# A change to a kernel

A Trainium2 kernel in Tile. Each change is traced through the code before it is run; then its result is given, and at the end why.

## The inputs

The reference program's inputs, by name, type and shape:

~~~text
x: float32 [384, 1024]
src: int32 [12672]
dst: int32 [12672]
edge_type_5: int32 [12672]
edge_type_6: int32 [12672]
L0_gnn_edge_type_weights: float32 [4]
L0_gnn_wq: float32 [1024, 1024]
L0_gnn_bq: float32 [1024]
L0_gnn_wk: float32 [1024, 1024]
L0_gnn_bk: float32 [1024]
L0_gnn_wv: float32 [1024, 1024]
L0_gnn_bv: float32 [1024]
L0_gnn_wiq: float32 [1024, 1024]
L0_gnn_biq: float32 [1024]
L0_gnn_wik: float32 [1024, 1024]
L0_gnn_bik: float32 [1024]
L0_gnn_wiv: float32 [1024, 1024]
L0_gnn_biv: float32 [1024]
L0_gnn_wo: float32 [1024, 1024]
L0_gnn_bo: float32 [1024]
L1_gnn_w_in: float32 [1024, 768]
L1_gnn_b_in: float32 [768]
L1_gnn_basis: float32 [2, 4, 768, 768]
L1_gnn_comp: float32 [2, 6, 4]
L1_gnn_root: float32 [2, 768, 768]
L1_gnn_conv_bias: float32 [2, 768]
L1_gnn_bn_gamma: float32 [2, 768]
L1_gnn_bn_beta: float32 [2, 768]
L1_gnn_w_out: float32 [768, 1024]
L1_gnn_b_out: float32 [1024]
L1_gnn_ln_gamma: float32 [1024]
L1_gnn_ln_beta: float32 [1024]
~~~

## The kernel

This version passes the check below. Parts that the changes do not touch are left out, as marked.

~~~python
import math
from contextlib import ExitStack
import numpy as np
import concourse.bass as bass
import concourse.tile as tile
from concourse import mybir
from concourse._compat import with_exitstack
F32 = mybir.dt.float32
F16 = mybir.dt.float16
BF16 = mybir.dt.bfloat16
I32 = mybir.dt.int32
AF = mybir.ActivationFunctionType
ALU = mybir.AluOpType
P = 128
N = 384
NT = N // P
E = 12672
EC = E // P
D = 1024
KD = D // P
H = 16
HD = D // H
DC = 768
KC = DC // P
HC = DC // 2
HN = N // 2
R = 6
B = 4
L = 2
LN_EPS = 1e-5
BN_EPS = 1e-5
NEG = -1e30
MT = 4
PER = 27
PAD = MT * PER
PIECES = (0, 3, 6, 9, 12, 15, 18, 21, 24, PER)
MCELLS, ACELLS = N * N, N * R * N
BQ, BK, BV, BIQ, BIK, BIV, B_IN, CB, GAM, BET, NCOL = 0, 8, 16, 24, 32, 40, 48, 54, 66, 78, 90
R_BO, R_BOUT, R_LNG, R_LNB = range(4)
@with_exitstack
def gnn_kernel(ctx: ExitStack, tc: tile.TileContext, out, x, edges, chunks, cols, rows, small,
               wq, wk, wv, wiq, wik, wiv, wo, w_in, basis, root, w_out):
    nc = tc.nc
    PSUM = bass.MemoryType.PSUM
    ctx.enter_context(tc.manual_schedule(engines={mybir.EngineType.PE, mybir.EngineType.Pool, mybir.EngineType.SP,
                                                  mybir.EngineType.DVE}))
    const = ctx.enter_context(tc.tile_pool(name="const", bufs=1))
    wpool = ctx.enter_context(tc.tile_pool(name="wpool", bufs=5))
    keep = ctx.enter_context(tc.tile_pool(name="keep", bufs=1))
    tiny = ctx.enter_context(tc.tile_pool(name="tiny", bufs=4))
    tables = ctx.enter_context(tc.tile_pool(name="tables", bufs=1, space=bass.MemoryType.DRAM))
    psum = ctx.enter_context(tc.tile_pool(name="psum", bufs=1, space=PSUM))
    ring = list(range(8))
    def bank(i, name):
        return psum.tile([P, 512], F32, tag=f"bank{i}", name=name)
    def next_bank(name, among=range(8)):
        i = next(i for i in ring if i in among)
        ring.remove(i)
        ring.append(i)
        return bank(i, name)
    def wload(src, name):
        w = wpool.tile([P, *src.shape[1:]], F32, tag="w", name=name)
        nc.sync.dma_start(w, src)
        return w
    turn = [0]
    def evacuate(dst, src, bias=None, relu=False):
        turn[0] ^= 1
        if turn[0]:
            if relu:
                nc.scalar.activation(dst, src, AF.Relu, bias=0.0 if bias is None else bias)
            elif bias is not None:
                nc.scalar.activation(dst, src, AF.Identity, bias=bias)
            else:
                nc.scalar.copy(dst, src)
        elif relu:
            if bias is None:
                nc.vector.tensor_scalar(dst, src, 0.0, None, ALU.max)
            else:
                nc.vector.tensor_scalar(dst, src, bias, 0.0, ALU.add, ALU.max)
        elif bias is not None:
            nc.vector.tensor_scalar(dst, src, bias, None, ALU.add)
        else:
            nc.vector.tensor_copy(dst, src)
    x_sb = keep.tile([P, NT, D], F32, name="x_sb")
    for t in range(NT):
        nc.sync.dma_start(x_sb[:, t, :], x[t * P:(t + 1) * P, :])
    cols_sb = const.tile([P, NCOL], F32, name="cols_sb")
    nc.scalar.dma_start(cols_sb, cols)
    small_sb = const.tile([P, 52], F32, name="small_sb")
    jp = const.tile([P, P], I32, name="jp")
    nc.gpsimd.iota(jp, pattern=[[1, P]], base=0, channel_multiplier=-1)
    ident = const.tile([P, P], F32, name="ident")
    nc.vector.tensor_scalar(ident, jp, 0.0, None, ALU.is_equal)
    ones = const.tile([P, P], F32, name="ones")
    nc.gpsimd.memset(ones, 1.0)
    hT = keep.tile([P, KD, N], F32, tag="hT", name="hT")
    mask8 = keep.tile([P, NT, N], F32, tag="mask8", name="mask8")
    def row_sums(src, n=2):
        st = tiny.tile([P, 4, 6], F32, tag="st", name="st")[:, :n, :]
        for j in range(n):
            nc.vector.bn_stats(st[:, j, :], src(j))
        return st
    def row_spread(st):
        mv = tiny.tile([P, 2], F32, tag="mv", name="mv")
        nc.vector.bn_aggr(mv, st.rearrange("p a b -> p (a b)"))
        sd = tiny.tile([P, 1], F32, tag="sd", name="sd")
        nc.vector.tensor_scalar(sd, mv[:, 1:2], LN_EPS, None, ALU.add)
        nc.scalar.activation(sd, sd, AF.Sqrt)
        return mv, sd
    def spread_of_x(t):
        return row_spread(row_sums(lambda j: x_sb[:, t, j * 512:(j + 1) * 512]))
    def norm(t, h, mv, sd, parts=1):
        nc.vector.reciprocal(sd, sd)
        for cs in np.split(np.arange(D), parts):
            cs = slice(cs[0], cs[-1] + 1)
            nc.vector.tensor_scalar(h[:, cs], x_sb[:, t, cs], mv[:, 0:1], sd, ALU.subtract, ALU.mult)
    def relu_T(dst, t, h, turns=(None, None)):
        for k in range(0, KD, 4):
            ps = next_bank("ps_h")
            for j in range(4):
                nc.tensor.transpose(ps[:, j * P:(j + 1) * P], h[:, (k + j) * P:(k + j + 1) * P], ident)
            if turns[k // 4] is not None:
                turn[0] = turns[k // 4]
            evacuate(dst[:, k:k + 4, t * P:(t + 1) * P], ps.rearrange("p (k n) -> p k n", k=4), relu=True)
    mtab = [tables.tile([MCELLS + P, 1], F32, name=f"mtab{i}") for i in range(MT)]
    atab = [tables.tile([ACELLS + P, 1], F32, name=f"atab{i}") for i in range(2)]
    keys_d = tables.tile([PAD, P], I32, name="keys_d")
    def edge_steps(ep):
        nat = ep.tile([EC, 3, P], I32, name="nat")
        nc.sync.dma_start(nat, chunks)
        edges_i = ep.tile([P, 4, EC], I32, name="edges_i")
        nc.sync.dma_start(edges_i, edges)
        none = ep.tile([P, NT * N], F32, tag="V1", name="none")
        nc.gpsimd.memset(none, 8.0 * NEG)
        zero = ep.tile([P, NT * N], F32, tag="V2", name="zero")
        nc.gpsimd.memset(zero, 0.0)
        yield
        cell_n = ep.tile([EC, P], F32, name="cell_n")
        nc.vector.scalar_tensor_tensor(cell_n, nat[:, 0, :], float(N), nat[:, 1, :], ALU.mult, ALU.add)
        keys_n = ep.tile([EC, P], I32, name="keys_n")
        nc.vector.scalar_tensor_tensor(keys_n, cell_n, 8.0, nat[:, 2, :], ALU.mult, ALU.add)
        nc.gpsimd.dma_start(keys_d[:EC], keys_n)
        own = ep.tile([P, 2, PAD], F32, name="own")
        sr = ep.tile([P, EC], F32, name="sr")
        key = ep.tile([P, EC], F32, name="key")
        nc.vector.scalar_tensor_tensor(own[:, 0, :EC], edges_i[:, 0, :], float(N), edges_i[:, 1, :], ALU.mult, ALU.add)
        nc.vector.scalar_tensor_tensor(key, own[:, 0, :EC], 8.0, edges_i[:, 3, :], ALU.mult, ALU.add)
        nc.vector.scalar_tensor_tensor(sr, edges_i[:, 0, :], float(R), edges_i[:, 3, :], ALU.mult, ALU.add)
        nc.vector.scalar_tensor_tensor(own[:, 1, :EC], sr, float(N), edges_i[:, 1, :], ALU.mult, ALU.add)
        part = ep.tile([P, 1], F32, name="part")
        nc.vector.tensor_scalar(part, jp[:, 0:1], -1.0, None, ALU.mult)
        away = ep.tile([P, 2, PAD], F32, name="away")
        for i, n in ((0, MCELLS), (1, ACELLS)):
            nc.vector.tensor_scalar(away[:, i, :EC], own[:, i, :EC], part, -1.0, ALU.subtract, ALU.mult)
            nc.vector.tensor_scalar(away[:, i, :EC], away[:, i, :EC], float(n), None, ALU.add)
        later = ep.tile([P, P], F32, name="later")
        nc.vector.tensor_scalar(later, jp, 0.0, None, ALU.is_gt)
        weigh = ep.tile([P, P], F32, name="weigh")
        nc.vector.tensor_scalar(weigh, later, 1023.0, 1.0, ALU.mult, ALU.add)
        nc.sync.dma_start(small_sb, small.to_broadcast([P, 52]))
        for i in range(MT):
            nc.sync.dma_start(mtab[i][:MCELLS, :].rearrange("(p f) o -> p (f o)", p=P), none)
        sp = ep.tile([P, 3, 4], F32, name="sp")
        nc.vector.scalar_tensor_tensor(sp[:, 0, :], small_sb[:, 0:4], -1.0, small_sb[:, 0:4], ALU.mult, ALU.min)
        nc.scalar.activation(sp[:, 0, :], sp[:, 0, :], AF.Exp)
        nc.vector.tensor_scalar(sp[:, 0, :], sp[:, 0, :], 1.0, None, ALU.add)
        nc.scalar.activation(sp[:, 0, :], sp[:, 0, :], AF.Ln)
        nc.vector.scalar_tensor_tensor(sp[:, 1, :], small_sb[:, 0:4], 0.0, sp[:, 0, :], ALU.max, ALU.add)
        nc.vector.tensor_scalar(sp[:, 2, :], sp[:, 1, :], 8.0, None, ALU.mult)
        code = ep.tile([P, EC], I32, name="code")
        nc.vector.tensor_scalar(code, edges_i[:, 2, :], 3.0, None, ALU.add)
        nc.vector.tensor_scalar(code, code, 3, None, ALU.bitwise_and)
        pick = ep.tile([P, EC], F32, name="pick")
        m_val = const.tile([P, EC], F32, name="m_val")
        nc.vector.tensor_scalar(m_val, code, 0.0, sp[:, 2, 0:1], ALU.is_equal, ALU.mult)
        for k in range(1, 4):
            nc.vector.tensor_scalar(pick, code, float(k), sp[:, 2, k:k + 1], ALU.is_equal, ALU.mult)
            nc.vector.tensor_tensor(m_val, m_val, pick, ALU.add)
        count = const.tile([P, 2, PAD], F32, name="count")
        at = const.tile([P, 2, PAD], I32, name="at")
        def tables_in(r):
            return MT if r < EC - (MT - 1) * PER else MT - 1
        def find_cells(p):
            r0, r1 = PIECES[p:p + 2]
            nt = tables_in(r0)
            keys, cells = [ep.tile([P, MT * 3, P], I32, tag=tag, name=tag, bufs=bufs)[:, :nt * (r1 - r0)]
                           for tag, bufs in (("keys", 3), ("cells", 1))]
            nc.sync.dma_start(keys.rearrange("p (j c) n -> p j (c n)", j=nt),
                              keys_d.rearrange("(j c) n -> j (c n)", j=MT)[None, :nt, r0 * P:r1 * P]
                              .to_broadcast([P, nt, (r1 - r0) * P]))
            nc.vector.tensor_scalar(cells, keys, 3, None, ALU.logical_shift_right)
            def rounds(v):
                return v.rearrange("p (j c) -> p j c", j=MT)[:, :nt, r0:r1]
            def find(i, row, mine, times, least):
                for n in range(nt * (r1 - r0)):
                    c = n // (r1 - r0) * PER + r0 + n % (r1 - r0)
                    same = ep.tile([P, P], F32, tag="same", name="same", bufs=2)
                    nc.vector.scalar_tensor_tensor(same, row[:, n, :], mine[:, c:c + 1], times,
                                                   ALU.is_equal, ALU.mult, accum_out=count[:, i, c:c + 1])
                off = ep.tile([P, MT, 3], F32, tag="off", name="off", bufs=2)[:, :nt, :]
                nc.vector.scalar_tensor_tensor(off, rounds(count[:, i, :]), least, rounds(away[:, i, :]),
                                               ALU.is_ge, ALU.mult)
                nc.vector.tensor_tensor(rounds(at[:, i, :]), off, rounds(own[:, i, :]), ALU.add)
            find(0, cells, own[:, 0, :], later, 1.0)
            return lambda: find(1, keys, key, weigh, 1024.0)
        def put_mask(c):
            nc.gpsimd.indirect_dma_start(mtab[c // PER][:, :], bass.IndirectOffsetOnAxis(at[:, 0, c:c + 1], 0),
                                         m_val[:, c:c + 1], None)
        def put_count():
            i, c = next(counts)
            nc.gpsimd.indirect_dma_start(atab[0 if i < 9 else i % 2][:, :],
                                         bass.IndirectOffsetOnAxis(at[:, 1, c:c + 1], 0),
                                         count[:, 1, c:c + 1], None, compute_op=ALU.add)
        def clear(i, r):
            nc.sync.dma_start(atab[i][:ACELLS, :].rearrange("(r p f) o -> r p (f o)", p=P, r=R)[r], zero)
        counts = enumerate(j * PER + r for r in range(PER) for j in range(tables_in(r)))
        def put_rounds(p):
            for r in range(*PIECES[p:p + 2]):
                for j in range(tables_in(r)):
                    put_mask(j * PER + r)
                for _ in range(r // 14):
                    put_count()
        rest = [find_cells(p) for p in range(3)]
        put_rounds(0)
        put_rounds(1)
        for find_more in rest:
            find_more()
        for step in range(2, 18):
            yield
            for i in {5: (0,), 6: (1,), 7: (2, 3), 8: (4, 5)}.get(step, (step - 4,) if 10 <= step < 16 else ()):
                clear(i // R, i % R)
            if step in (6, 8, 10, 12, 14, 16):
                find_cells(step // 2)()
            for p in {3: (2,), 9: (3,), 10: (4,), 11: (5,), 16: (6, 7), 17: (8,)}.get(step, ()):
                put_rounds(p)
        yield
        for i in range(EC - 13):
            put_count()
            if i == 1:
                V = [mask8] + [ep.tile([P, NT, N], F32, tag=f"V{j}", name=f"V{j}") for j in range(1, MT)]
                for v, tab in zip(V, mtab):
                    nc.gpsimd.dma_start(v, tab[:MCELLS, :].rearrange("(t p d) o -> p t (d o)", p=P, t=NT))
                for v in V[1:]:
                    given = ep.tile([P, NT, N], F32, tag="given", name="given")
                    nc.vector.tensor_scalar(given, v, 4.0 * NEG, None, ALU.is_gt)
                    nc.vector.copy_predicated(mask8, given.bitcast(I32), v)
                for n in range(NT):
                    blk = mask8[:, n, n * P:(n + 1) * P]
                    bare = ep.tile([P, P], F32, tag="bare", name="bare", bufs=2)
                    nc.vector.scalar_tensor_tensor(bare, blk, 4.0 * NEG, ident, ALU.is_lt, ALU.mult)
                    nc.vector.copy_predicated(blk, bare.bitcast(I32), sp[:, 2, 3:4].to_broadcast([P, P]))
    A = None
    def mix(l, r, At, bs=range(B)):
        for b in bs:
            w = small_sb[:, 4 + (l * R + r) * B + b:][:, :1]
            if r == 0:
                nc.scalar.activation(At[:, b], A[:, r], AF.Identity, scale=w)
            else:
                nc.vector.scalar_tensor_tensor(At[:, b], A[:, r], w, At[:, b], ALU.mult, ALU.add)
    sums = {}
    def add_up(r):
        sums[r] = late.tile([P, N], F32, tag="sum", name="sum", bufs=2)
        nc.gpsimd.tensor_tensor(sums[r], A[:, r, 0, :], A[:, r, 1, :], ALU.add)
        nc.gpsimd.tensor_tensor(sums[r], sums[r], A[:, r, 2, :], ALU.add)
    def add_tables(tab, *rs):
        for r in rs:
            nc.gpsimd.dma_start(A[:, r], tab[r], accum_op=ALU.add)
    def share(r):
        ps = next_bank("ps_cnt", ring[1:])
        nc.tensor.matmul(ps[:, :N], ones, sums[r], start=True, stop=True)
        rn = late.tile([P, N], F32, tag="rn", name="rn", bufs=2)
        nc.vector.tensor_scalar(rn, ps[:, :N], 1.0, None, ALU.max)
        nc.vector.reciprocal(rn, rn)
        nc.gpsimd.tensor_tensor(A[:, r], A[:, r], rn[:, None, :].to_broadcast([P, NT, N]), ALU.mult)
        if r + 2 < R:
            add_up(r + 2)
    with ExitStack() as inner:
        ap = inner.enter_context(tc.tile_pool(name="attn", bufs=2))
        def act_tile(name):
            return ap.tile([P, KD, N], F32, tag="T", name=name, bufs=4)
        def quarter(X, i, j):
            return X[:, i * 4:i * 4 + 4, j * HN:(j + 1) * HN]
        def node_sum(T, i, X, dst):
            a, b = {1: (quarter(X, 0, 1), quarter(X, 0, 0)), 2: (quarter(X, 1, 1), T.get(1)),
                    3: (quarter(X, 1, 1), quarter(X, 0, 1)), 4: (quarter(X, 1, 0), T.get(2))}[i]
            nc.vector.tensor_tensor(dst, a, b, ALU.subtract)
            T[i] = dst
        def output_sums(a, S):
            for i, x, y, op in ((0, a[1][0], a[1][1], ALU.add), (1, S[:, 0], a[0][0], ALU.subtract),
                                (2, a[0][0], a[1][0], ALU.subtract), (3, a[0][1], S[:, 1], ALU.subtract)):
                nc.vector.tensor_tensor(S[:, i], x, y, op)
            return S
        def multiply(ps, a, b, start=False):
            for k in range(4):
                nc.tensor.matmul(ps, a[:, k, :], b[:, k, :], start=start and k == 0, stop=(k == 3),
                                 skip_group_check=not start)
        def open_banks(name):
            pb, pc, pa = [next_bank(name)[:, :HN] for _ in range(3)]
            return pa, pb, pc
        def project(w, src, bias, name, on_part=None):
            dst = act_tile(name)
            for part in range(4):
                wt_ = wload(w[part], f"w_{name}")
                ps = [next_bank(f"ps_{name}") for _ in range(2)]
                cuts = (slice(0, HN), slice(HN, N)) if src is hT and part == 0 else (slice(0, N),)
                for c in cuts:
                    for o in range(2):
                        for k in range(KD):
                            nc.tensor.matmul(ps[o][:, c], wt_[:, k, o * P:(o + 1) * P], src[:, k, c],
                                             start=(k == 0 and c.start == 0), stop=(k == KD - 1 and c.stop == N),
                                             skip_group_check=True)
                for o in range(2):
                    oc = part * 2 + o
                    nc.scalar.activation(dst[:, oc, :], ps[o][:, :N], AF.Identity,
                                         bias=cols_sb[:, bias + oc:bias + oc + 1])
                if on_part:
                    on_part(part)
                fill(1)
            return dst
        def fill(n):
            for _ in range(n):
                if next(steps, "end") == "end":
                    break
        boB = ap.tile([P, D], F32, name="boB", bufs=1)
        with tc.tile_pool(name="edge", bufs=1, side="right") as ep:
            xn = ap.tile([P, NT, D], F32, tag="T", name="xn", bufs=4)
            with tc.manual_schedule(engines={mybir.EngineType.Activation}):
                def norm_on_act(t, mv, sd):
                    nc.vector.reciprocal(sd, sd)
                    off = tiny.tile([P, 1], F32, tag="off1", name="off1")
                    nc.vector.scalar_tensor_tensor(off, mv[:, 0:1], -1.0, sd, ALU.mult, ALU.mult)
                    nc.scalar.activation(xn[:, t, :], x_sb[:, t, :], AF.Identity, bias=off, scale=sd)
                half = lambda t: lambda j: x_sb[:, t, j * 512:(j + 1) * 512]
                ms0 = row_spread(row_sums(half(0)))
                st1 = row_sums(half(1))
                norm_on_act(0, *ms0)
                ms1 = row_spread(st1)
                st2 = row_sums(half(2))
                norm_on_act(1, *ms1)
                ms2 = row_spread(st2)
                relu_T(hT, 0, xn[:, 0, :], (0, 0))
                norm(2, xn[:, 2, :], *ms2, parts=2)
                relu_T(hT, 1, xn[:, 1, :], (1, 0))
                relu_T(hT, 2, xn[:, 2, :], (1, 0))
            steps = edge_steps(ep)
            q = project(wq, hT, BQ, "q")
            T = {}
            def sum_tile(i):
                return ep.tile([P, 4, HN], F32, tag=f"T{i}", name="T")
            plan = [(*i, part) for i in (("k", wk, BK), ("k2", wik, BIK), ("v", wv, BV)) for part in range(4)]
            loaded, S = [], []
            def prepare():
                name, w, _, part = plan[len(loaded)]
                wt_ = wload(w[part], f"w_{name}")
                loaded.append([[wt_[:, i * 4:i * 4 + 4, o * P:(o + 1) * P] for i in range(2)] for o in range(2)])
                S.append(output_sums(loaded[-1], ep.tile([P, 4, 4, P], F32, tag="S", name="S", bufs=2)))
            def at_the_end(part):
                if part == 3:
                    for i in (1, 2, 3, 4):
                        node_sum(T, i, hT, sum_tile(i))
                    prepare()
            q2 = project(wiq, q, BIQ, "q2", at_the_end)
            ctx.enter_context(tc.manual_schedule(engines={mybir.EngineType.Activation}))
            made = {}
            rest = lambda: None
            for n, (name, w, bias, part) in enumerate(plan):
                src = made["k"] if name == "k2" else hT
                if part == 0:
                    dst = made[name] = act_tile(name)
                if n + 1 < len(plan):
                    prepare()
                if n == 2:
                    nc.sync.dma_start(boB, rows[R_BO:R_BO + 1, :].to_broadcast([P, D]))
                if n < 10:
                    fill(1)
                a, s = loaded[n], S[n]
                pa, pb, pc = open_banks(f"ps_{name}")
                quads = [[dst[:, 2 * part + o, j * HN:(j + 1) * HN] for j in range(2)] for o in range(2)]
                bs = [cols_sb[:, bias + 2 * part + o:][:, :1] for o in range(2)]
                multiply(pa, a[0][0], quarter(src, 0, 0), True)
                multiply(pc, s[:, 0], T[1], True)
                nc.scalar.activation(quads[0][0], pa, AF.Identity, bias=bs[0])
                nc.scalar.activation(quads[1][1], pc, AF.Identity, bias=bs[1])
                rest()
                multiply(pa, s[:, 1], T[2])
                nc.scalar.activation(quads[0][1], pa, AF.Identity, bias=bs[0])
                multiply(pb, a[0][1], quarter(src, 1, 0), True)
                nc.vector.tensor_tensor(quads[0][0], quads[0][0], pb, ALU.add)
                ends = part == 3 and name != "v"
                follow = dst if name == "k" else hT
                if ends:
                    node_sum(T, 1, follow, sum_tile(1))
                multiply(pa, s[:, 2], T[3])
                nc.vector.tensor_tensor(quads[1][1], quads[1][1], pa, ALU.add)
                multiply(pc, s[:, 3], quarter(src, 1, 1))
                nc.vector.tensor_tensor(quads[0][1], quads[0][1], pc, ALU.add)
                if ends:
                    node_sum(T, 2, follow, sum_tile(2))
                    node_sum(T, 3, follow, sum_tile(3))
                def rest(pa=pa, a=a, t=T[4], out=quads[1][0], b=bs[1], follow=follow if ends else None):
                    multiply(pa, a[1][1], t)
                    nc.scalar.activation(out, pa, AF.Identity, bias=b)
                    if follow is not None:
                        node_sum(T, 4, follow, sum_tile(4))
                if name == "v" and part < NT:
                    nc.vector.tensor_tensor(x_sb[:, part, :], x_sb[:, part, :], boB, ALU.add)
            rest()
            k2, v = made["k2"], made["v"]
            v2 = ap.tile([P, NT, D], F32, tag="T", name="v2", bufs=4)
            def second_v(half, t, w):
                ps = next_bank("ps_v2", (4, 5, 6, 7))
                for k in range(KD):
                    nc.tensor.matmul(ps, v[:, k, t * P:(t + 1) * P], w[k // 4][:, k % 4, :],
                                     start=(k == 0), stop=(k == KD - 1))
                return lambda: nc.scalar.copy(v2[:, t, half * 512:(half + 1) * 512], ps)
            for half in range(2):
                w = [wload(wiv[half, j], "w_v2") for j in range(2)]
                for t in range(NT - 2 * half):
                    second_v(half, t, w)()
            fill(1000)
        late = ctx.enter_context(tc.tile_pool(name="late", bufs=1, side="right"))
        soft_stack = ExitStack()
        soft = soft_stack.enter_context(tc.tile_pool(name="soft", bufs=1, side="right"))
        At = late.tile([P, B, NT, N], F32, name="At")
        A = late.tile([P, R, NT, N], F32, tag="A", name="A")
        prA = keep.tile([P, KD, N], F32, tag="hT", name="prA")
        prB = soft.tile([P, KD, N], F32, name="prB")
# ... lines 428 to 430 left out
        STEPS = (H // 2) * NT
        def pair(g):
            return g // NT, g % NT
        def probs(g):
            i = g % 8
            return (prA if i < 4 else prB)[:, 2 * (i % 4):2 * (i % 4) + 2, :]
        score = {}
        def scores(g):
            hc, t = pair(g)
            score[g] = [bank(g % 2 * 2 + j, "ps_s") for j in range(2)]
            for j in range(2):
                ho = slice(j * HD, (j + 1) * HD)
                nc.tensor.matmul(score[g][j][:, :N], q2[ho, hc, t * P:(t + 1) * P], k2[ho, hc, :],
                                 start=True, stop=True)
        total = {}
        def exponents(g):
            t = g % NT
            total[g] = tiny.tile([P, 2], F32, tag="total", name="total")
            tops = tiny.tile([P, 2], F32, tag="top", name="top")
            s = []
            for j, ps in enumerate(score.pop(g)):
                s.append(soft.tile([P, N], F32, tag="s", name="s", bufs=4))
                nc.vector.tensor_tensor_reduce(s[j], ps[:, :N], mask8[:, t, :], -scale, 3.0e38,
                                               ALU.add, ALU.min, tops[:, j:j + 1])
            for j in range(2):
                nc.scalar.activation(probs(g)[:, j, :], s[j], AF.Exp, bias=tops[:, j:j + 1], scale=-1.0,
                                     accum_out=total[g][:, j:j + 1])
        def normalise(g):
            inv = tiny.tile([P, 2], F32, tag="inv", name="inv")
            nc.vector.reciprocal(inv, total.pop(g))
            for j in range(2):
                nc.vector.tensor_scalar(probs(g)[:, j, :], probs(g)[:, j, :], inv[:, j:j + 1], None, ALU.mult)
        def turned(g):
            return At[:, g % 4, 0:2, :]
        def turn_probs(g):
            p, m = pair(g)
            for j in range(2):
                ps = next_bank("ps_pT", (4, 5, 6))
                for t in range(NT):
                    nc.tensor.transpose(ps[:, t * P:(t + 1) * P], probs(NT * p + t)[:, j, m * P:(m + 1) * P], ident)
                (nc.scalar.copy if j else nc.vector.tensor_copy)(turned(g)[:, j, :], ps[:, :N])
        pso = {}
        def gather(g):
            p, m = pair(g)
            if m == 0:
                pso[p] = bank(7, "ps_o")
            for j in range(2):
                h = 2 * p + j
                nc.tensor.matmul(pso[p][j * HD:(j + 1) * HD, :N], v2[:, m, h * HD:(h + 1) * HD], turned(g)[:, j, :],
                                 start=(m == 0), stop=(m == NT - 1))
            if m == NT - 1:
                nc.scalar.activation(attT[:, p, :], pso.pop(p)[:, :N], AF.Identity, bias=cols_sb[:, BIV + p:BIV + p + 1])
        def multiply_o(ps, t, half, ks):
            for k in ks:
                nc.tensor.matmul(ps, attT[:, k, t * P:(t + 1) * P], w_o[half][k // 4][:, k % 4, :],
                                 start=(k == 0), stop=(k == KD - 1))
        LEAD = 5
# ... lines 488 to 500 left out
        for g in range(STEPS + 1):
# ... lines 502 to 510 left out
            if g == STEPS:
                ps_y = [next_bank("ps_y", range(7)) for _ in range(2)]
                multiply_o(ps_y[0], 0, 0, range(KD - 1))
            if g > 0:
                gather(g - 1)
            if f + 2 == STEPS:
                w_x = [act_tile("w_x") for _ in range(2)]
                for half in range(2):
                    nc.sync.dma_start(w_x[half], w_in[half])
                tabs = [tab[:ACELLS, :].rearrange("(t p r d) o -> r p t (d o)", p=P, r=R, t=NT) for tab in atab]
                w_first = [wload(basis[0, 0, part], "w_c") for part in range(3)]
                w_first += [wload(basis[0, 1, part], "w_c") for part in range(2)]
                for r in range(R):
                    nc.sync.dma_start(A[:, r], tabs[0][r])
                add_tables(tabs[1], 0, 1, 2)
                add_up(0)
                add_up(1)
                add_tables(tabs[1], 3, 4, 5)
        soft_stack.close()
        xtp = ctx.enter_context(tc.tile_pool(name="xtp", bufs=2, side="right"))
        spare = xtp.tile([P, 3, 4, HN], F32, tag="XT", name="spare")
        XT = xtp.tile([P, KC, N], F32, tag="XT", name="XT")
        T4 = keep.tile([P, 4, HN], F32, tag="mask8", name="T4")
        T = {}
        S = At.rearrange("p b t n -> p (b t n)")
        S = [S[:, i * 2048:(i + 1) * 2048].rearrange("p (i k o) -> p i k o", i=4, k=4) for i in range(2)]
        a = [[[w_x[oc // 3][:, i * 4:i * 4 + 4, oc % 3 * P:(oc % 3 + 1) * P] for i in range(2)]
              for oc in (2 * p, 2 * p + 1)] for p in range(3)]
        h2T = keep.tile([P, KD, N], F32, tag="hT", name="h2T")
        xn = ap.tile([P, NT, D], F32, tag="T", name="xn", bufs=4)
        for t in range(NT):
            last = t == NT - 1
            for half in range(2):
                hs = slice(half * 512, (half + 1) * 512)
                if last and half:
                    for j in range(2):
                        ps = next_bank("ps_y")[:, :256]
                        cs = slice(j * 256, (j + 1) * 256)
                        for k in range(KD):
                            nc.tensor.matmul(ps, attT[:, k, t * P:(t + 1) * P], w_o[1][k // 4][:, k % 4, cs],
                                             start=(k == 0), stop=(k == KD - 1))
                        add_y(512 + j * 256, ps)
                    continue
                if t:
                    ps = next_bank("ps_y")
                    multiply_o(ps, t, half, range(KD))
                else:
                    ps = ps_y[half]
                    if half == 0:
                        multiply_o(ps_y[1], 0, 1, range(KD - 1))
                    multiply_o(ps, 0, half, [KD - 1])
                if half == 0:
                    st = tiny.tile([P, 4, 6], F32, tag="st", name="st")
                def add_y(c0, ps):
                    cs = slice(c0, c0 + ps.shape[1])
                    nc.vector.tensor_tensor(x_sb[:, t, cs], ps, x_sb[:, t, cs], ALU.add)
                    for c in range(c0, cs.stop, 256):
                        nc.vector.bn_stats(st[:, c // 256, :], x_sb[:, t, c:c + 256])
                add_y(half * 512, ps)
            norm(t, xn[:, t, :], *row_spread(st), parts=2 if last else 1)
            if not last:
                output_sums(a[t], S[t])
            if t:
                relu_T(h2T, t - 1, xn[:, t - 1, :])
        banks = [open_banks("ps_x") for _ in range(2)]
        def first_products(p):
            pa, pb, _ = banks[p]
            multiply(pa, a[p][0][0], quarter(h2T, 0, 0), True)
            multiply(pb, a[p][0][1], quarter(h2T, 1, 0), True)
        first_products(0)
        relu_T(h2T, NT - 1, xn[:, NT - 1, :], (0, 1))
        first_products(1)
        for i in (1, 2, 3):
            node_sum(T, i, h2T, spare[:, i - 1])
        node_sum(T, 4, h2T, T4)
        rest = lambda: None
        for p in range(3):
            s = S[p % 2]
# ... lines 589 to 594 left out
            def add_up_quad(quad, ps):
                nc.vector.tensor_tensor(quad, quad, ps, ALU.add)
                nc.scalar.activation(quad, quad, AF.Relu)
            nc.scalar.activation(quads[0][0], pa, AF.Identity, bias=bs[0])
            add_up_quad(quads[0][0], pb)
            multiply(pc, s[:, 0], T[1], True)
            nc.scalar.activation(quads[1][1], pc, AF.Identity, bias=bs[1])
            rest()
            multiply(pa, s[:, 1], T[2])
            nc.scalar.activation(quads[0][1], pa, AF.Identity, bias=bs[0])
# ... lines 605 to 608 left out
            if p == 0:
                output_sums(a[2], S[0])
            def rest(pa=pa, x=a[p][1][1], quad=quads[1][0], b=bs[1]):
                multiply(pa, x, T[4])
                nc.scalar.activation(quad, pa, AF.Relu, bias=b)
        rest()
    with tc.tile_pool(name="conv", bufs=1) as cp:
        def block(X, n, i):
            return X.rearrange("p (c i) n -> p i c n", i=2)[:, i, :, n * P:(n + 1) * P]
        def node_sums(X):
            S = cp.tile([P, 4, 3, P], F32, tag="S", name="S")
            for i, a, b, op in ((0, block(X, 1, 0), block(X, 1, 1), ALU.add), (1, S[:, 0], block(X, 0, 0), ALU.subtract),
                                (2, block(X, 0, 0), block(X, 1, 0), ALU.subtract),
                                (3, block(X, 0, 1), S[:, 1], ALU.subtract)):
                nc.vector.tensor_tensor(S[:, i], a, b, op)
            return S
        def weight_sums(w):
            T13 = keep.tile([P, 3, 2, HC], F32, tag="hT", name="T13")
            T2 = keep.tile([P, 3, HC], F32, tag="mask8", name="T2")
            for c in range(3):
                nc.vector.tensor_tensor(T13[:, c], w[c][:, :, HC:], w[c][:, 0, :].rearrange("p (o d) -> p o d", o=2),
                                        ALU.subtract)
                nc.vector.tensor_tensor(T2[:, c], w[c][:, 1, HC:], T13[:, c, 0], ALU.subtract)
            return T13[:, :, 0], T2, T13[:, :, 1]
        def last_sums(w, T2):
            T4 = cp.tile([P, 3, HC], F32, tag="T4", name="T4")
            for c in range(3):
                nc.vector.tensor_tensor(T4[:, c], w[c][:, 1, :HC], T2[:, c], ALU.subtract)
            return T4
        w_first = [w_first[:3], w_first[3:]]
        def load_basis(l, b):
            w = w_first.pop(0) if w_first else []
            return w + [wload(basis[l, b, part], "w_c") for part in range(len(w), 3)]
        def shares(*rs):
            return lambda: [share(r) for r in rs]
        def mixes(l, r, *bs):
            return lambda: mix(l, r, At, bs)
# ... lines 646 to 655 left out
        def go_between(*site):
            between.pop(site, lambda: None)()
        S = node_sums(XT)
        w = load_basis(0, 0)
        T = weight_sums(w)
        for l in range(L):
            H_ = []
            rest = lambda: None
            for b in range(B):
                H_.append(cp.tile([P, NT, DC], F32, tag="H", name="H", bufs=4))
# ... lines 666 to 668 left out
                def times(ps, x, y, start=False):
                    for c in range(3):
                        nc.tensor.matmul(ps, x[:, c], y(c), start=start and c == 0, stop=(c == 2),
                                         skip_group_check=not start)
# ... lines 673 to 692 left out
                nc.vector.tensor_tensor(hs[1][1], hs[1][1], pa, ALU.add)
                def rest(pa=pa, X=XT, T4=T4, dst=hs[1][0]):
                    times(pa, block(X, 1, 1), lambda c: T4[:, c])
                    nc.scalar.copy(dst, pa)
                if b + 1 < B:
                    w = load_basis(l, b + 1)
                    T = weight_sums(w)
                go_between(l, b, 4)
            w = [wload(root[l, part], "w_c") for part in range(3)]
            XN = xtp.tile([P, KC, N], F32, tag="XT", name="XN")
# ... lines 703 to 711 left out
            else:
                rowsB = late.tile([P, 3, D], F32, tag="A", name="rowsB")
                for j, r in enumerate((R_BOUT, R_LNG, R_LNB)):
                    nc.scalar.dma_start(rowsB[:, j, :], rows[r:r + 1, :].to_broadcast([P, D]))
            def add_neighbours(o, bs):
                for b in bs:
                    for n in range(NT):
                        nc.tensor.matmul(pr[o], H_[b][:, n, o * P:(o + 1) * P], At[:, b, n, :],
                                         start=False, stop=(b == B - 1 and n == NT - 1))
            for o in range(KC):
                add_neighbours(o, (0, 1))
            for o in range(KC):
# ... lines 724 to 726 left out
                u = cp.tile([P, N], F32, tag="u", name="u", bufs=2)
                nc.scalar.activation(u, ps, AF.Relu, bias=cols_sb[:, CB + c:CB + c + 1])
                nc.vector.tensor_tensor(XN[:, o, :], u, XT[:, o, :], ALU.add)
                st = tiny.tile([P, 6], F32, tag="stb", name="stb")
                nc.vector.bn_stats(st, XN[:, o, :])
                mv = tiny.tile([P, 2], F32, tag="mvb", name="mvb")
                nc.vector.bn_aggr(mv, st)
                sc = tiny.tile([P, 3], F32, tag="sc", name="sc")
# ... lines 735 to 741 left out
                if o == 2 and l + 1 < L:
                    T = weight_sums(w)
            XT = XN
            if l + 1 < L:
                S = node_sums(XT)
# ... lines 747 to 749 left out
        for t in range(NT):
            hf = cp.tile([P, NT * DC], F32, tag="H", name="hf", bufs=4)[:, :D]
# ... lines 752 to 760 left out
            st = tiny.tile([P, 4, 6], F32, tag="st", name="st")
# ... lines 762 to 773 left out
def _by_outputs(w, n):
    *lead, i, o = w.shape
    w = w.reshape(*lead, i // P, P, n, o // n)
    m = len(lead)
    return w.transpose(*range(m), m + 2, m + 1, m, m + 3)
def _by_rows(w, n):
    *lead, i, o = w.shape
    w = w.reshape(*lead, n, i // P // n, P, o)
    m = len(lead)
    return w.transpose(*range(m), m, m + 2, m + 1, m + 3)
def _by_inputs(w):
    i, o = w.shape
    return w.reshape(2, i // P // 2, P, 2, o // 2).transpose(3, 0, 2, 1, 4)
def _column(v):
    return v.reshape(-1, P).T
def kernel(**inputs):
# ... lines 790 to 793 left out
    chunks = np.stack([a[k].reshape(EC, P) for k in ("src", "dst", "edge_type_6")], axis=1)
# ... lines 795 to 798 left out
    small = np.concatenate([g0("edge_type_weights"), g1("comp").reshape(-1)])
# ... lines 800 to 813 left out
    args = [nc.dram_tensor(k, v.shape, mybir.dt.from_np(v.dtype), kind="ExternalInput").ap()
            for k, v in arrays.items()]
    out = nc.dram_tensor("out", (N, D), F32, kind="ExternalOutput").ap()
# ... lines 817 to 820 left out
~~~

## The check

Each version is built for the chip and then run in the instruction-level simulator with its race detector on. The run must end, and the outputs must be finite and agree with the reference within bounds. A version can fail by a data race, a semaphore race, a deadlock, NaN or inf, wrong values, a read of memory that it has not written, or a refusal by the build. The simulator fills memory that was never written with NaN and refuses most reads of bytes that still belong to an earlier tile. Tile gives a tile its slot at its first write; tiles of one tag take their slots in the order in which the code first writes them, while other ready work may be reordered; a deadlock over slots is found when the kernel is built.

## Change 1, to the kernel above

~~~diff
--- before.py
+++ after.py
@@ -33,7 +33,8 @@
 MT = 4
 PER = 27
 PAD = MT * PER
-PIECES = (0, 3, 6, 9, 12, 15, 18, 21, 24, PER)
+DEALT = 7
+PIECES = (0, 1, 3, 6, 9, 12, 15, 18, 21, 24, PER)
 MCELLS, ACELLS = N * N, N * R * N
 BQ, BK, BV, BIQ, BIK, BIV, B_IN, CB, GAM, BET, NCOL = 0, 8, 16, 24, 32, 40, 48, 54, 66, 78, 90
 R_BO, R_BOUT, R_LNG, R_LNB = range(4)
@@ -84,6 +85,10 @@
     x_sb = keep.tile([P, NT, D], F32, name="x_sb")
     for t in range(NT):
         nc.sync.dma_start(x_sb[:, t, :], x[t * P:(t + 1) * P, :])
+    nat = const.tile([EC, 3, P], I32, name="nat")
+    nc.sync.dma_start(nat, chunks)
+    cell_n = const.tile([EC, P], F32, name="cell_n")
+    keys_n = const.tile([EC, P], I32, name="keys_n")
     cols_sb = const.tile([P, NCOL], F32, name="cols_sb")
     nc.scalar.dma_start(cols_sb, cols)
     small_sb = const.tile([P, 52], F32, name="small_sb")
@@ -94,6 +99,9 @@
     ones = const.tile([P, P], F32, name="ones")
     nc.gpsimd.memset(ones, 1.0)
     hT = keep.tile([P, KD, N], F32, tag="hT", name="hT")
+    ps = next_bank("ps_warm")
+    for _ in range(22):
+        nc.tensor.matmul(ps[:, :P], ones, ones, start=True, stop=True)
     mask8 = keep.tile([P, NT, N], F32, tag="mask8", name="mask8")
     def row_sums(src, n=2):
         st = tiny.tile([P, 4, 6], F32, tag="st", name="st")[:, :n, :]
@@ -125,21 +133,15 @@
     mtab = [tables.tile([MCELLS + P, 1], F32, name=f"mtab{i}") for i in range(MT)]
     atab = [tables.tile([ACELLS + P, 1], F32, name=f"atab{i}") for i in range(2)]
     keys_d = tables.tile([PAD, P], I32, name="keys_d")
-    def edge_steps(ep):
-        nat = ep.tile([EC, 3, P], I32, name="nat")
-        nc.sync.dma_start(nat, chunks)
+    def edge_steps(ep, none, zero):
         edges_i = ep.tile([P, 4, EC], I32, name="edges_i")
         nc.sync.dma_start(edges_i, edges)
-        none = ep.tile([P, NT * N], F32, tag="V1", name="none")
-        nc.gpsimd.memset(none, 8.0 * NEG)
-        zero = ep.tile([P, NT * N], F32, tag="V2", name="zero")
-        nc.gpsimd.memset(zero, 0.0)
+        nc.sync.dma_start(small_sb, small.to_broadcast([P, 52]))
+        def clear_mask(i):
+            nc.sync.dma_start(mtab[i][:MCELLS, :].rearrange("(p f) o -> p (f o)", p=P), none)
+        clear_mask(0)
+        clear_mask(1)
         yield
-        cell_n = ep.tile([EC, P], F32, name="cell_n")
-        nc.vector.scalar_tensor_tensor(cell_n, nat[:, 0, :], float(N), nat[:, 1, :], ALU.mult, ALU.add)
-        keys_n = ep.tile([EC, P], I32, name="keys_n")
-        nc.vector.scalar_tensor_tensor(keys_n, cell_n, 8.0, nat[:, 2, :], ALU.mult, ALU.add)
-        nc.gpsimd.dma_start(keys_d[:EC], keys_n)
         own = ep.tile([P, 2, PAD], F32, name="own")
         sr = ep.tile([P, EC], F32, name="sr")
         key = ep.tile([P, EC], F32, name="key")
@@ -157,9 +159,6 @@
         nc.vector.tensor_scalar(later, jp, 0.0, None, ALU.is_gt)
         weigh = ep.tile([P, P], F32, name="weigh")
         nc.vector.tensor_scalar(weigh, later, 1023.0, 1.0, ALU.mult, ALU.add)
-        nc.sync.dma_start(small_sb, small.to_broadcast([P, 52]))
-        for i in range(MT):
-            nc.sync.dma_start(mtab[i][:MCELLS, :].rearrange("(p f) o -> p (f o)", p=P), none)
         sp = ep.tile([P, 3, 4], F32, name="sp")
         nc.vector.scalar_tensor_tensor(sp[:, 0, :], small_sb[:, 0:4], -1.0, small_sb[:, 0:4], ALU.mult, ALU.min)
         nc.scalar.activation(sp[:, 0, :], sp[:, 0, :], AF.Exp)
@@ -197,7 +196,7 @@
                     same = ep.tile([P, P], F32, tag="same", name="same", bufs=2)
                     nc.vector.scalar_tensor_tensor(same, row[:, n, :], mine[:, c:c + 1], times,
                                                    ALU.is_equal, ALU.mult, accum_out=count[:, i, c:c + 1])
-                off = ep.tile([P, MT, 3], F32, tag="off", name="off", bufs=2)[:, :nt, :]
+                off = ep.tile([P, MT, 3], F32, tag="off", name="off", bufs=2)[:, :nt, :r1 - r0]
                 nc.vector.scalar_tensor_tensor(off, rounds(count[:, i, :]), least, rounds(away[:, i, :]),
                                                ALU.is_ge, ALU.mult)
                 nc.vector.tensor_tensor(rounds(at[:, i, :]), off, rounds(own[:, i, :]), ALU.add)
@@ -218,23 +217,26 @@
             for r in range(*PIECES[p:p + 2]):
                 for j in range(tables_in(r)):
                     put_mask(j * PER + r)
-                for _ in range(r // 14):
+                if r >= DEALT:
                     put_count()
-        rest = [find_cells(p) for p in range(3)]
-        put_rounds(0)
-        put_rounds(1)
+        rest = [find_cells(0)]
+        clear_mask(2)
+        clear_mask(3)
+        rest += [find_cells(p) for p in (1, 2)]
+        for p in range(3):
+            put_rounds(p)
         for find_more in rest:
             find_more()
         for step in range(2, 18):
             yield
             for i in {5: (0,), 6: (1,), 7: (2, 3), 8: (4, 5)}.get(step, (step - 4,) if 10 <= step < 16 else ()):
                 clear(i // R, i % R)
-            if step in (6, 8, 10, 12, 14, 16):
-                find_cells(step // 2)()
-            for p in {3: (2,), 9: (3,), 10: (4,), 11: (5,), 16: (6, 7), 17: (8,)}.get(step, ()):
+            if step in (4, 6, 8, 10, 12, 14, 16):
+                find_cells(step // 2 + 1)()
+            for p in {3: (3,), 9: (4,), 10: (5,), 11: (6,), 16: (7, 8), 17: (9,)}.get(step, ()):
                 put_rounds(p)
         yield
-        for i in range(EC - 13):
+        for i in range(EC - PER + DEALT):
             put_count()
             if i == 1:
                 V = [mask8] + [ep.tile([P, NT, N], F32, tag=f"V{j}", name=f"V{j}") for j in range(1, MT)]
@@ -262,9 +264,6 @@
         sums[r] = late.tile([P, N], F32, tag="sum", name="sum", bufs=2)
         nc.gpsimd.tensor_tensor(sums[r], A[:, r, 0, :], A[:, r, 1, :], ALU.add)
         nc.gpsimd.tensor_tensor(sums[r], sums[r], A[:, r, 2, :], ALU.add)
-    def add_tables(tab, *rs):
-        for r in rs:
-            nc.gpsimd.dma_start(A[:, r], tab[r], accum_op=ALU.add)
     def share(r):
         ps = next_bank("ps_cnt", ring[1:])
         nc.tensor.matmul(ps[:, :N], ones, sums[r], start=True, stop=True)
@@ -297,7 +296,7 @@
         def open_banks(name):
             pb, pc, pa = [next_bank(name)[:, :HN] for _ in range(3)]
             return pa, pb, pc
-        def project(w, src, bias, name, on_part=None):
+        def project(w, src, bias, name, on_part=None, on_start=None):
             dst = act_tile(name)
             for part in range(4):
                 wt_ = wload(w[part], f"w_{name}")
@@ -309,6 +308,8 @@
                             nc.tensor.matmul(ps[o][:, c], wt_[:, k, o * P:(o + 1) * P], src[:, k, c],
                                              start=(k == 0 and c.start == 0), stop=(k == KD - 1 and c.stop == N),
                                              skip_group_check=True)
+                        if on_start:
+                            on_start = on_start()
                 for o in range(2):
                     oc = part * 2 + o
                     nc.scalar.activation(dst[:, oc, :], ps[o][:, :N], AF.Identity,
@@ -323,6 +324,10 @@
                     break
         boB = ap.tile([P, D], F32, name="boB", bufs=1)
         with tc.tile_pool(name="edge", bufs=1, side="right") as ep:
+            none = ep.tile([P, NT * N], F32, tag="V1", name="none")
+            nc.gpsimd.memset(none, 8.0 * NEG)
+            zero = ep.tile([P, NT * N], F32, tag="V2", name="zero")
+            nc.gpsimd.memset(zero, 0.0)
             xn = ap.tile([P, NT, D], F32, tag="T", name="xn", bufs=4)
             with tc.manual_schedule(engines={mybir.EngineType.Activation}):
                 def norm_on_act(t, mv, sd):
@@ -331,19 +336,22 @@
                     nc.vector.scalar_tensor_tensor(off, mv[:, 0:1], -1.0, sd, ALU.mult, ALU.mult)
                     nc.scalar.activation(xn[:, t, :], x_sb[:, t, :], AF.Identity, bias=off, scale=sd)
                 half = lambda t: lambda j: x_sb[:, t, j * 512:(j + 1) * 512]
-                ms0 = row_spread(row_sums(half(0)))
-                st1 = row_sums(half(1))
-                norm_on_act(0, *ms0)
-                ms1 = row_spread(st1)
+                norm_on_act(0, *row_spread(row_sums(half(0))))
+                ms1 = row_spread(row_sums(half(1)))
+                nc.vector.scalar_tensor_tensor(cell_n, nat[:, 0, :], float(N), nat[:, 1, :], ALU.mult, ALU.add)
+                norm_on_act(1, *ms1)
                 st2 = row_sums(half(2))
-                norm_on_act(1, *ms1)
+                nc.vector.scalar_tensor_tensor(keys_n, cell_n, 8.0, nat[:, 2, :], ALU.mult, ALU.add)
+                nc.gpsimd.dma_start(keys_d[:EC], keys_n)
                 ms2 = row_spread(st2)
                 relu_T(hT, 0, xn[:, 0, :], (0, 0))
                 norm(2, xn[:, 2, :], *ms2, parts=2)
                 relu_T(hT, 1, xn[:, 1, :], (1, 0))
-                relu_T(hT, 2, xn[:, 2, :], (1, 0))
-            steps = edge_steps(ep)
-            q = project(wq, hT, BQ, "q")
+            steps = edge_steps(ep, none, zero)
+            def last_chunk():
+                with tc.manual_schedule(engines={mybir.EngineType.Activation}):
+                    relu_T(hT, 2, xn[:, 2, :], (1, 0))
+            q = project(wq, hT, BQ, "q", on_start=last_chunk)
             T = {}
             def sum_tile(i):
                 return ep.tile([P, 4, HN], F32, tag=f"T{i}", name="T")
@@ -520,12 +528,14 @@
                 tabs = [tab[:ACELLS, :].rearrange("(t p r d) o -> r p t (d o)", p=P, r=R, t=NT) for tab in atab]
                 w_first = [wload(basis[0, 0, part], "w_c") for part in range(3)]
                 w_first += [wload(basis[0, 1, part], "w_c") for part in range(2)]
+                for r in range(2):
+                    nc.sync.dma_start(A[:, r], tabs[0][r])
                 for r in range(R):
-                    nc.sync.dma_start(A[:, r], tabs[0][r])
-                add_tables(tabs[1], 0, 1, 2)
-                add_up(0)
-                add_up(1)
-                add_tables(tabs[1], 3, 4, 5)
+                    nc.gpsimd.dma_start(A[:, r], tabs[1][r], accum_op=ALU.add)
+                    if r + 2 < R:
+                        nc.gpsimd.dma_start(A[:, r + 2], tabs[0][r + 2])
+                    if 0 < r < 3:
+                        add_up(r - 1)
         soft_stack.close()
         xtp = ctx.enter_context(tc.tile_pool(name="xtp", bufs=2, side="right"))
         spare = xtp.tile([P, 3, 4, HN], F32, tag="XT", name="spare")
~~~

### Trace

1. Hunks in order.
- `DEALT = 7`; `PIECES` gains a cut at 1, giving 10 pieces: p0=(0,1), p1=(1,3), p2=(3,6), p3=(6,9), p4=(9,12), p5=(12,15), p6=(15,18), p7=(18,21), p8=(21,24), p9=(24,27).
- `nat`, `cell_n`, `keys_n` move to pool `const`; `nat` is loaded early.
- 22 warm-up matmuls `ones`×`ones` into `next_bank("ps_warm")`, tag `bank0`.
- `edge_steps(ep, none, zero)`: `small_sb` load and `clear_mask(0)`, `(1)` come before the first yield.
- The old `small_sb` load and the four `mtab` clears are removed.
- `off` is sliced to `:r1 - r0`.
- `put_rounds` calls `put_count()` once per round r ≥ 7; new schedule of `find_cells` and `put_rounds`; tail loop `EC - PER + DEALT`.
- `add_tables` removed.
- `project` gains `on_start`.
- `none`, `zero` (tags V1, V2) are set before `xn`.
- Norm block reordered; `cell_n`, `keys_n`, `keys_d` written there; `relu_T(hT, 2, ...)` moves into `last_chunk`.
- Loads of `A` reordered, partly on GpSimd.

2. Warm-up. `ring` is 0..7, so the tile is `bank0`. Output `[128,128]` fp32, inputs are SBUF fp32 `ones`, written by `nc.gpsimd.memset(ones, 1.0)` earlier. Every matmul has `start=True, stop=True`. Nothing reads the tile; ring becomes 1..7,0. Only bank numbers shift.

3. `last_chunk` and banks. `relu_T` for t=0 takes banks 1, 2; t=1 takes 3, 4. `project` part 0 takes `ps` = banks 5, 6. After c=`slice(0, HN)`, o=0, `on_start()` runs and `relu_T(hT, 2, ...)` takes 7 and 0. Neither is 5 or 6, so the open group in bank 5 keeps its bits. `last_chunk` returns None, so it runs once. Does a matmul read `hT` columns 256..383 before they are written? The first cut reads `src[:, k, 0:192]`, tiles 0 and 1. The second cut, 192..384, is traced after `last_chunk`. Its input `xn[:, 2, :]` comes from `norm(2, ...)` earlier. Closed by `cuts = (slice(0, HN), slice(HN, N))`.

4. Moved edge inputs. `nat` is loaded before `cell_n` reads it; `keys_n` follows `cell_n`; `keys_d[:EC]` is stored before any `find_cells`. `none` and `zero` are set before `clear_mask(0)` at the first `fill`. `clear_mask(2)`, `(3)` come before `put_rounds(0)`. `small_sb` is loaded before `sp` reads it. EC = 99, so `tables_in(r)` is 4 for r < 99 − 81 = 18 and 3 after; 18·4 + 9·3 = 99. p7 starts at 18, so no piece straddles that edge, and `keys_d` rows read end at 81+17 = 98. `off` for p0 is `[P,4,1]`, matching `rounds`. The const growth is about 2.5 KiB, moved from `ep`.

5. Tag `keys`, bufs 3. `rest` holds p0, p1, p2, whose `keys` are read again in `find_more`; three live tiles, three slots. Later calls run `find_cells(...)()` at once. No slot cycle arises here.

6. Which piece is found when. `rest` covers p0, p1, p2. Then `find_cells(step // 2 + 1)()` at steps 4, 6, 8, 10, 12, 14, 16 gives p3, p4, p5, p6, p7, p8, p9. `put_rounds`: before the loop p0, p1, p2; step 3: p3; step 9: p4; step 10: p5; step 11: p6; step 16: p7, p8; step 17: p9. Pairs of find step and put step: p4 6/9, p5 8/10, p6 10/11, p7 12/16, p8 14/16, p9 16/17, all in order. For p3: put at step 3, find at step 4. In the passing version step 3 put p2, which `rest` had already found.

7. Follow step 3. `put_rounds(3)` runs r = 6, 7, 8 with j = 0..3. First call: `put_mask(6)`, reading `bass.IndirectOffsetOnAxis(at[:, 0, c:c + 1], 0)` with c = 6. Who has written `at[:, 0, 6]`? The only writer is `nc.vector.tensor_tensor(rounds(at[:, i, :]), off, rounds(own[:, i, :]), ALU.add)`, over columns j·27 + r0..r1−1. So far r = 0..5 are written: columns 0..5, 27..32, 54..59, 81..86. Column 6 is written only by `find_cells(3)` at step 4, later in the trace. `at` is a `const` tile with no memset. So the twelve `put_mask` calls for columns 6..8, 33..35, 60..62, 87..89 read offsets that were never written. The write at step 4 is traced after these reads, so dependency tracking sees write-after-read and orders the write behind them; the fault is there on every schedule. The bytes are either refused as unwritten, or the NaN fill read as int32 is a huge offset, far beyond `MCELLS + P` = 147584 rows, an out-of-bounds scatter. Either way it is the same class.

8. `put_count` against clears. `counts` runs r-major: i = 0..3 is r=0, i = 4..7 is r=1. At step 3, r = 7 and 8 each call `put_count`: i=0 (c=0) and i=1 (c=27), both into `atab[0]` with `compute_op=ALU.add`. `at[:, 1]` and `count[:, 1]` for r=0 were written by `find_more`. But `clear(0, 0)` comes at step 5, and `atab[0]` is cleared over steps 5..8. In the passing version the first `put_count` came at r = 14, step 10. So at step 3 the accumulate reads DRAM of `atab[0]` that nothing has written, and the later clear would wipe these counts. This is a second unwritten read, traced after `put_mask(6)`: the order is four masks of r=6, four of r=7, then the first count.

9. Count total. Rounds 7..26 give 20 calls, the tail gives 99 − 27 + 7 = 79; 99 in all, so `next(counts)` does not run out at build. Step 9 uses i = 2..4, step 10 i = 5..7, step 11 i = 8..10; i = 9 goes to `atab[1]`. Clears for `atab[1]` are index step − 4 = 6..11 at steps 10..15, so at step 11 only r = 0, 1 of `atab[1]` are cleared, while i=9 scatters across it. That is a third fault, later than the others.

10. Loads of `A`. r=0,1 are loaded on sync; trip r accumulates `tabs[1][r]` onto `A[:, r]`, loaded earlier (r=2 loaded on trip 0, r=5 on trip 3). `add_up(0)` on trip 1 and `add_up(1)` on trip 2 follow their accumulates. Accumulation is issued from GpSimd, which the Trainium skill's page DMA: Bandwidth & Descriptors names as the only path for it; the order of load and accumulate rests on Tile's tracking of the same bytes. Lines 428 to 510 are partly left out and are not judged.

11. Weighing. No printed line points to a refusal at build: shapes agree, banks are free, the count total holds. The first certain fault at run time is `put_mask(6)` at step 3 reading `at[:, 0, 6:7]`, written only at step 4; right behind it is the accumulate into uncleared `atab[0]`. Both are reads of unwritten memory or an out-of-bounds access. NaN or wrong values would only follow if the simulator let these through. The forecast is G.

Verdict before the run: it reads memory that it has not written, or goes out of bounds (chance of passing: 2 in 100).

### Result

The version read memory that it had not written, or went out of bounds.

~~~text
RuntimeError: Attempt to read data for sbuf tensor at_319 (id: 48) accessed memory that's uninitialized
~~~

## Trying a fix

Step 7 found this fault: the uninitialized sbuf tensor `at_319` is `at`, read by `put_rounds(3)` at step 3, before `find_cells(3)`. The repair must also satisfy steps 8 and 9: counts start after `atab[0]` is cleared, and none enters `atab[1]` before step 16.

~~~diff
--- before.py
+++ after.py
@@ -208,5 +208,5 @@
         def put_count():
             i, c = next(counts)
-            nc.gpsimd.indirect_dma_start(atab[0 if i < 9 else i % 2][:, :],
+            nc.gpsimd.indirect_dma_start(atab[0 if i < 11 else i % 2][:, :],
                                          bass.IndirectOffsetOnAxis(at[:, 1, c:c + 1], 0),
                                          count[:, 1, c:c + 1], None, compute_op=ALU.add)
@@ -234,5 +234,5 @@
             if step in (4, 6, 8, 10, 12, 14, 16):
                 find_cells(step // 2 + 1)()
-            for p in {3: (3,), 9: (4,), 10: (5,), 11: (6,), 16: (7, 8), 17: (9,)}.get(step, ()):
+            for p in {9: (3, 4), 10: (5,), 11: (6,), 16: (7, 8), 17: (9,)}.get(step, ()):
                 put_rounds(p)
         yield
~~~

Piece 3 is found at step 4 and put at step 9, after the clears of `atab[0]` end at step 8. Steps 9 to 11 deal counts 0 to 10, all into `atab[0]`; count 11 comes at step 16, after `atab[1]` is cleared. The total stays 20 + 79 = 99 and no tile grows. The remaining risk is a fault hidden behind this one, in the reordered loads of `A` or the moved edge inputs. A pass is likelier than not. Chance of passing: 80 in 100.

The patched version passed the check.

The run confirms the repaired order in the simulator; the patched version was not run on a chip. The patch cures the fault. It gives up the twelve scatters of piece 3 at step 3: they wait in Pool's program order until step 9. Only the counts need the clears, so the masks alone could follow the find at step 4. The changed threshold was not tested alone.

## Why change 1 failed

The rule comes from the code: a piece is found before it is put, because `find_cells` holds the only writer of `at`, which has no memset. In the passing kernel `rest` had found rounds 6 to 8 before step 3 put them. The new cuts leave `rest` only rounds 0 to 5: the find of rounds 6 to 8 moved to step 4, while their put stayed at step 3.

A second rule binds the counts: an accumulating scatter comes after the last clear of the bytes it adds to. A chip would be harmed too (not run): the mask scatter would use leftover SBUF bytes as row offsets.

The trace in hindsight. Steps 6 and 7 decided it: "put at step 3, find at step 4". The result settles step 7's doubt: the unwritten bytes of `at` were refused; the message names no out-of-bounds offset. The accumulate of step 8 into uncleared `atab[0]` is absent from the patched version, whose first counts come at step 9, after the clears of step 8. The fault of step 9 is absent too: `i < 11` keeps counts 9 and 10 in `atab[0]`, and count 11 comes at step 16, after the last clear at step 15. Neither fault was run alone. Step 10 rested on Tile's tracking and left-out lines.

To carry over. When a cut is added to a piece list and the step tables that find, clear and scatter are renumbered, write out for every piece the step that finds it and the step that puts it. Check also that each accumulating scatter comes after the last clear of its table.
